# A change to a kernel

A Trainium2 kernel in Tile. Each change is traced through the code before it is run; then its result is given, and at the end why.

## The inputs

The reference program's inputs, by name, type and shape:

~~~text
x: float32 [4, 256, 256]
itok_BxS_13_99985: int32 [4, 256]
ctx_2048: float32 [4, 256, 256]
itok_BxS_0_1023: int32 [4, 256]
mask_BxSx4224_bf0: bool [4, 256, 528]
L0_ffn_gate_w: float32 [256, 768]
L0_ffn_up_w: float32 [256, 768]
L0_ffn_down_w: float32 [768, 256]
L0_ffn_gate_scale: float32 [768]
L0_ffn_up_scale: float32 [768]
L0_ffn_down_scale: float32 [256]
L1_ffn_w1: float32 [704, 256]
L1_ffn_w2: float32 [256, 704]
L1_ffn_w3: float32 [704, 256]
L2_xattn_wq: float32 [256, 256]
L2_xattn_wk: float32 [256, 256]
L2_xattn_wv: float32 [256, 256]
L2_xattn_wo: float32 [256, 256]
L2_ffn_gate_w: float32 [1024, 256]
L2_ffn_gate_b: float32 [1024]
L2_ffn_val_w: float32 [1024, 256]
L2_ffn_val_b: float32 [1024]
L2_ffn_out_w: float32 [256, 1024]
L2_ffn_out_b: float32 [256]
L3_xattn_W_kvc: float32 [256, 64]
L3_xattn_W_dq: float32 [256, 96]
L3_xattn_W_uq: float32 [96, 2048]
L3_xattn_W_qr: float32 [96, 1024]
L3_xattn_W_uk: float32 [64, 2048]
L3_xattn_W_kr: float32 [64, 64]
L3_xattn_W_uv: float32 [64, 2048]
L3_xattn_W_o: float32 [2048, 256]
L3_ffn_gate_w: float32 [256, 64]
L3_ffn_gate_proj_w: float32 [64, 256, 96]
L3_ffn_up_proj_w: float32 [64, 256, 96]
L3_ffn_down_proj_w: float32 [64, 96, 256]
~~~

## The kernel

This version passes the check below. Parts that the changes do not touch are left out, as marked.

~~~python
from contextlib import ExitStack
from functools import partial
import numpy as np
import concourse.bacc as bacc
import concourse.bass as bass
import concourse.tile as tile
from concourse import mybir
from concourse._compat import with_exitstack
from concourse.bass_utils import run_bass_kernel_spmd
from concourse.masks import make_identity
F32 = mybir.dt.float32
BF16 = mybir.dt.bfloat16
I32 = mybir.dt.int32
AF = mybir.ActivationFunctionType
ALU = mybir.AluOpType
AX = mybir.AxisListType
P = 128
B, S, D = 4, 256, 256
NTOK = B * S
NT = NTOK // P
CH = 512
NCH = NTOK // CH
TPC = CH // P
LN_EPS = 1e-5
QEPS = 1e-5
ROUND = 1.5 * 2.0**23
E0, VOCAB_PER_E0 = 4, 12500 // 4
I0 = 768
H1, DH1 = 8, 32
I1 = 704
I2 = 1024
H3, HD3, R3, QC3, KVC3, LOOKBACK = 16, 128, 64, 96, 64, 8
NEG = 1e30
E3, I3, K3 = 64, 96, 8
ORDERED = {mybir.EngineType.PE, mybir.EngineType.DVE, mybir.EngineType.Activation,
           mybir.EngineType.Pool}
GROUP, WEIGHTS, FIRST = 4, 6, 2
AHEAD = 6
BOUND = (48, 48, 56, 58, E3, E3, E3, E3)
LOADS = ((0, 1), (2,), (3,), (4, 5), (6, 7))
ON_PE = (3, 4, 5, 6, 7)
CAP = 192
HALF = P // 2
RPP = 2 * CAP // P
NROWS = E3 * CAP
NPAIR = NTOK * K3
NSTAGE = 9
HX = 7
HW = D + 1
def chunks_of(n):
    return [(i, min(P, n - i)) for i in range(0, n, P)]
PE, DVE, ACT, POOL, SP = "PE", "DVE", "ACT", "POOL", "SP"
REACH = 0.06
LAST, GAP = {PE: 0.12, ACT: 0.09, DVE: 0.05}, {POOL: 0.04}
NA2, NA4 = 18, 6
LANES = (3, 2)
LATER = 20.0
PULL, SKEW = 0.00368, 28.0
DUE = dict(x0=0.0, f0=50.0, x1=70.0, f1=100.0, x2=140.0, f2=190.0, q3=140.0, h3=260.0, t3=240.0)
DUE_WEIGHTS = dict(fp8=80.0, f1=170.0, p2=330.0, f2=160.0, win=250.0, kv=240.0, p3=200.0)
class Buf:
    def __init__(self, ap=None, role=None, slot=None, ready=None):
        self.ap, self.role, self.slot, self.ready, self.used = ap, role, slot, ready, 0.0
    def __getitem__(self, key):
        return self.ap[key]
class Op:
    def __init__(self, engine, us, reads=(), writes=(), new=(), func=None, kb=0):
        self.engine, self.us, self.reads, self.writes = engine, us, reads, writes
        self.new, self.func, self.kb = new, func, kb
class Join:
    def __init__(self, threads):
        self.threads = threads
class Thread:
    def __init__(self, gen, due):
        self.gen, self.due, self.done, self.request = gen, due, False, None
class Flow:
    def __init__(self):
        self.free = dict.fromkeys((PE, DVE, ACT, POOL, SP), 0.0)
        self.func, self.dma = None, 0.0
        self.roles, self.makers, self.threads, self.parts = {}, {}, [], {}
    def role(self, name, n, make=None):
        self.roles[name], self.makers[name] = [0.0] * n, make
    def part(self, name, role, n):
        self.parts[name] = role, n
    def slots(self, name):
        role, n = self.parts.get(name, (name, None))
        return self.roles[role][:n]
    def go(self, gen, due=0.0):
        th = Thread(gen, due)
        self.threads.append(th)
        self.resume(th, None)
        return th
    def resume(self, th, value):
        try:
            th.request = th.gen.send(value)
            while isinstance(th.request, float):
                th.due, th.request = th.request, th.gen.send(None)
        except StopIteration:
            th.done = True
            self.threads.remove(th)
    def release(self, *bufs):
        for b in bufs:
            self.roles[b.role][b.slot] = max(b.used, b.ready or 0.0)
    def start(self, op):
        t = self.free.get(op.engine, 0.0)
        for b in op.reads:
            if b.ready is None:
                return None
            t = max(t, b.ready)
        for b in op.writes:
            t = max(t, b.used, b.ready or 0.0)
        need = {}
        for spec in op.new:
            need[spec[0]] = need.get(spec[0], 0) + 1
        for name, n in need.items():
            times = sorted(x for x in self.slots(name) if x is not None)
            if len(times) < n:
                return None
            t = max(t, times[n - 1])
        return t
    def take(self, spec):
        name, args = spec[0], spec[1:]
        k = min((x, k) for k, x in enumerate(self.slots(name)) if x is not None)[1]
        name = self.parts.get(name, (name,))[0]
        self.roles[name][k] = None
        make = self.makers[name]
        return Buf(make(k, *args) if make else None, name, k)
    def run(self):
        while self.threads:
            best = None
            for th in list(self.threads):
                q = th.request
                if isinstance(q, Join):
                    if all(x.done for x in q.threads):
                        self.resume(th, None)
                        best = None
                        break
                    continue
                t = self.start(q)
                if t is None:
                    continue
                swap = 1.3 if q.func and q.func != self.func else 0.0
                key = (t + swap + PULL * th.due, th.due)
                if best is None or key < best[0]:
                    best = key, th, t, swap
            else:
                if best is None:
                    raise RuntimeError(self.roles, [
                        (th.gen.__name__, getattr(th.request, "engine", "join"),
                         [s[0] for s in getattr(th.request, "new", ())]) for th in self.threads
                    ])
                _, th, t, swap = best
                op = th.request
                if op.func:
                    self.func = op.func
                end = t + swap + op.us
                whole = end
                if op.engine:
                    self.free[op.engine] = end + GAP.get(op.engine, 0.0)
                    whole += REACH + LAST.get(op.engine, 0.0)
                if op.kb:
                    self.dma = max(self.dma, end) + op.kb / 250.0
                    whole = self.dma + 2.0
                got = [self.take(spec) for spec in op.new]
                for b in op.reads:
                    b.used = max(b.used, whole)
                for b in list(op.writes) + got:
                    b.used, b.ready = max(b.used, whole), whole
                self.resume(th, got[0] if len(got) == 1 else got)
    @property
    def now(self):
        return max(self.free.values())
@with_exitstack
def model(ctx: ExitStack, tc: tile.TileContext, a: dict, out: bass.AP):
    nc = tc.nc
    PSUM = bass.MemoryType.PSUM
    const = ctx.enter_context(tc.tile_pool(name="const", bufs=1))
    small = ctx.enter_context(tc.tile_pool(name="small", bufs=6))
    dram = ctx.enter_context(tc.tile_pool(name="dram", bufs=1, space=bass.MemoryType.DRAM))
    before_experts = ExitStack()
    early = ctx.enter_context(tc.tile_pool(name="early", bufs=1))
    stage = before_experts.enter_context(tc.tile_pool(name="stage", bufs=1))
    acts = before_experts.enter_context(tc.tile_pool(name="acts", bufs=1))
    banks = before_experts.enter_context(tc.tile_pool(name="banks", bufs=1, space=PSUM))
    def scal(n, name):
        return small.tile([P, n], F32, tag=f"s{n}", name=name)
    def held(pool, shape, name, dtype=F32):
        return pool.tile(shape, dtype, tag=name, name=name)
    xb = [held(const, [P, 2, D], f"x{b}") for b in range(B)]
    def x_t(t):
        return xb[t // 2][:, t % 2, :]
    ident = held(const, [P, P], "ident")
    make_identity(nc, ident)
    identb = held(const, [P, P], "identb", BF16)
    nc.vector.tensor_copy(identb, ident)
    ones = held(const, [P, P], "ones")
    nc.gpsimd.memset(ones, 1.0)
    mhalf = held(const, [P, 1], "mhalf")
    nc.gpsimd.memset(mhalf, -0.5)
    rnd = held(const, [P, 2], "rnd")
    nc.gpsimd.memset(rnd[:, 0:1], ROUND)
    nc.gpsimd.memset(rnd[:, 1:2], -ROUND)
    order_of = held(const, [P, max(NT * E3, 2 * HW)], "order")
    nc.gpsimd.memset(order_of, 0.0)
    order = order_of[:, : NT * E3].rearrange("p (t e) -> p t e", t=NT)
    blank, blank_row = order_of[:, :HW], order_of[:, HW : 2 * HW]
    nc.gpsimd.memset(blank_row[:, D : D + 1].bitcast(I32), NPAIR)
    hs = dram.tile([NROWS, HW], F32, tag="hs", name="hs")
    yd = dram.tile([NPAIR, D], F32, tag="yd", name="yd")
    ctxT = held(early, [P, 2, NTOK], "ctxT")
    cx = held(early, [P, NT, D], "cx")
    ids = held(const, [P, 2 * NT], "ids", I32)
    idf = held(const, [P, 2 * NT], "idf")
    emask = held(early, [P, E0, NT], "emask")
    sc0 = held(early, [P, 12], "sc0")
    dsc0 = held(early, [P, D], "dsc0")
    b2o = held(early, [P, D], "b2o")
    q1_both = held(early, [P, 2, 2 * I1], "q1", BF16)
    q1 = [q1_both[:, k, :] for k in range(2)]
    q12 = held(early, [P, 2 * RPP * HW], "q12", BF16)
    q2 = [held(early, [P, 2 * I2], f"q2{k}", BF16) for k in range(3)]
    means = held(early, [P, 8], "means")
    wmask = held(early, [P, NT, S], "wmask", BF16)
    kvc = held(const, [P, NT, KVC3], "kvc")
    kpos = held(early, [P, S], "kpos")
    mid = held(early, [P, NT], "mid")
    lower, upper = slice(0, KVC3), slice(KVC3, P)
    w3 = {
        "w3_dq": held(const, [P, 2, QC3], "w3_dq"),
        "w3_kvc": held(const, [P, 2, 2, KVC3], "w3_kvc"),
        "w3_kr": held(const, [KVC3, 2, R3], "w3_kr"),
        "w3_krot": held(const, [KVC3, 2, R3], "w3_krot"),
    }
    rope = held(const, [P, 2, S], "rope")
    wrot3 = held(const, [QC3, H3 * R3], "wrot3")
    gate3 = held(const, [P, 2, E3], "gate3")
    tri = held(const, [P, P], "tri", BF16)
    nc.gpsimd.memset(tri, 1.0)
    nc.gpsimd.affine_select(
        out=tri, in_=tri, pattern=[[1, P]], compare_op=ALU.is_gt, fill=0.0, base=0,
        channel_multiplier=-1,
    )
    onesb = held(const, [P, P], "onesb", BF16)
    nc.gpsimd.memset(onesb, 1.0)
    first_i = held(const, [P, E3], "first_i", I32)
    nc.gpsimd.iota(first_i, pattern=[[-CAP, E3]], base=NROWS, channel_multiplier=0)
    first = held(const, [P, E3], "first")
    nc.vector.tensor_copy(first, first_i)
    sel = held(const, [P, NT, E3], "sel", BF16)
    lgs = q1_both.rearrange("p k i -> p (k i)")[:, 2 * RPP * HW : 2 * RPP * HW + 2 * NT * E3]
    lgs = lgs.bitcast(F32).rearrange("p (t e) -> p t e", t=NT)
    tops = held(const, [P, NT, 2 * K3], "tops")
    rstds = held(const, [P, NT], "rstds")
    slots = held(const, [P, NT, K3], "slots", I32)
    over = held(const, [P, NT], "over")
    bound = held(const, [P, K3], "bound")
    for j in range(K3):
        nc.gpsimd.memset(bound[:, j : j + 1], float(NROWS - BOUND[j] * CAP))
    choice_w = held(const, [P, NT, K3], "choice_w")
    tick = held(const, [1, 1], "tick")
    nc.sync.dma_start(ids, a["ids"])
    for b in range(2):
        nc.sync.dma_start(xb[b], a["x"][b].rearrange("(h p) d -> p h d", p=P))
        for e in (2 * b, 2 * b + 1):
            cols = slice(e * S, (e + 1) * S)
            nc.scalar.dma_start(
                ctxT[:, :, cols], a["ctxT"][:, cols].rearrange("(c p) r -> p c r", p=P)
            )
    for b in range(2, B):
        nc.sync.dma_start(xb[b], a["x"][b].rearrange("(h p) d -> p h d", p=P))
    nc.vector.tensor_copy(idf, ids)
    seg = idf[:, NT:]
    below = scal(NT, "below0")
    odd = held(early, [P, 2, NT], "odd")
    nc.vector.tensor_scalar(
        odd[:, 0, :], idf[:, :NT], float((E0 - 1) * VOCAB_PER_E0), 1.0 / (P + 1), ALU.is_lt, ALU.mult
    )
    nc.vector.tensor_scalar(below, seg, 0.0, None, ALU.is_lt)
    nc.vector.scalar_tensor_tensor(odd[:, 1, :], seg, float(P - 1), below, ALU.is_gt, ALU.add)
    ps = banks.tile([P, 2, NT], F32, tag="bank0", name="ps_far")
    nc.tensor.matmul(ps, ones, odd, start=True, stop=True)
    n_odd = scal(1, "n_odd")
    nc.vector.tensor_reduce(n_odd, ps, AX.XY, ALU.add)
    far_i = small.tile([P, 1], I32, tag="far_i", name="far_i", bufs=1)
    nc.vector.tensor_scalar(far_i, n_odd, 1.0 - 0.5 / (P + 1), None, ALU.is_gt)
    few = held(early, [P, NT], "few")
    nc.vector.tensor_scalar(few, idf[:, :NT], float((E0 - 1) * VOCAB_PER_E0), None, ALU.is_lt)
    kpos_i = held(early, [P, S], "kpos_i", I32)
    nc.gpsimd.iota(kpos_i, pattern=[[1, S]], base=0, channel_multiplier=0)
    nc.gpsimd.tensor_copy(kpos, kpos_i)
    nc.gpsimd.tensor_scalar(mid, seg, LOOKBACK / 2.0, None, ALU.subtract)
    for e in range(E0):
        lo, hi = float(e * VOCAB_PER_E0), float((e + 1) * VOCAB_PER_E0)
        m = emask[:, e, :]
        if e == 0:
            nc.vector.tensor_scalar(m, idf[:, :NT], hi, None, ALU.is_lt)
        elif e == E0 - 1:
            nc.vector.tensor_scalar(m, idf[:, :NT], lo, None, ALU.is_ge)
        else:
            below = scal(NT, "below")
            nc.vector.tensor_scalar(below, idf[:, :NT], hi, None, ALU.is_lt)
            nc.vector.scalar_tensor_tensor(m, idf[:, :NT], lo, below, ALU.is_ge, ALU.mult)
    def expert_parts(gu, dn):
        return (
            gu.rearrange("p (e c i) -> p e c i", e=GROUP, c=2), dn.rearrange("p (e d) -> p e d", e=GROUP)
        )
    def expert_sources(k):
        es = slice(k * GROUP, (k + 1) * GROUP)
        return a["w3_gu"][:, es, :, :], a["w3_dn"][:, es, :]
    first_weights = [
        (expert_parts(v[:, : GROUP * 4 * I3], q2[k].bitcast(F32)[:I3, : GROUP * D]), k)
        for k, v in enumerate(
            (cx.rearrange("p t d -> p (t d)"), ctxT.rearrange("p c r -> p (c r)"))
        )
    ]
    readers = []
    puts = [[] for _ in range(K3)]
    def needs(ld, group, wanted, reason):
        for w in wanted:
            tc.add_manual_dep(
                ld.ins, w.name,
                mybir.DependencyInfo(mybir.DependencyClass.Sync, mybir.DependencyReason.DATA),
                reason=reason,
            )
        tc.declare_no_dep(ld.ins, group=group, keep=wanted + readers, reason=reason)
        tc.add_to_no_dep_group(group, ld.ins)
        readers.append(ld.ins)
    hbs = {
        p: v[:, : 2 * RPP * HW].bitcast(F32).rearrange("p (j d) -> p j d", j=RPP)
        for p, v in enumerate(
            (q2[2], q1_both.rearrange("p k i -> p (k i)"), q12, wmask.rearrange("p t s -> p (t s)"))
        )
    }
    in_early = len(hbs)
    def fill_rows(p, since):
        rows = hs[2 * p * CAP : 2 * (p + 1) * CAP, :].rearrange("(e r) d -> r e d", e=2)
        wanted = [i for n, js in zip(since, puts[: 2 * p + 2]) for i in js[n:]]
        for dst, source in (
            (hbs[p][:, ::2, :], rows[:P]),
            (hbs[p][:HALF, 1, :], rows[P:, 0]),
            (hbs[p][HALF:, 1, :], rows[P:, 1]),
        ):
            needs(nc.sync.dma_start(dst, source), "put", wanted, "rows of these choices alone")
    def layers(nk):
        flow = Flow()
        go, release = flow.go, flow.release
        def due(b, stage):
            return DUE[stage] + SKEW * b
        def maker(pool, tag):
            return lambda k, shape, name, dtype=F32: pool.tile(
                shape, dtype, tag=f"{tag}{k}", name=name
            )
        def stage_tile(k, name):
            return stage.tile([P, K3 * HW], F32, tag=f"stg{k}", name=name)
        flow.role("bank", 8, maker(banks, "bank"))
        flow.role("a2", NA2, maker(acts, "a2"))
        flow.role("a4", NA4, maker(acts, "a4"))
        flow.role("sc", 32, maker(acts, "sc"))
        flow.role("stg", NSTAGE, stage_tile)
        flow.part("hx", "stg", HX)
        flow.role("lane", LANES[0])
        flow.role("lane3", LANES[1])
        def bank(shape, name):
            return ("bank", shape, name)
        def a2(shape, name, dtype=F32):
            return ("a2", shape, name, dtype)
        def a4(shape, name):
            return ("a4", shape, name)
        def sc(name):
            return ("sc", [P, 16], name)
        X = [Buf(ready=3.0 + t) for t in range(NT)]
        CT = [Buf(ready=5.0 + b) for b in range(B)]
        CX, SC0, DSC0 = (Buf() for _ in range(3))
        CX4 = [Buf() for _ in range(B)]
        FP8 = [[Buf() for _ in range(3)] for _ in range(3)]
        MEAN1, MEAN12, MEAN2, MEAN22 = (Buf() for _ in range(4))
        B2, B2O = Buf(), Buf()
        MVO, GC2 = Buf(), [Buf() for _ in range(B)]
        loads = {}
        W3K, ROPE, WROT, GATE3, GATE3C = (Buf() for _ in range(5))
        WQ3, BO3 = Buf(), Buf()
        KEYS3 = [Buf() for _ in range(B)]
        WIN = [Buf() for _ in range(NT)]
        SEL = [Buf() for _ in range(NT)]
        def chunked(t, c):
            return t.rearrange("p (c i) -> p c i", c=c)
        def parts_of(name, c):
            return a[name].rearrange("(c p) i -> p c i", p=P)
        def loader():
            def fill(name, b):
                l = loads[name]
                l.ap, l.role, l.slot, l.ready, l.used = b.ap, b.role, b.slot, b.ready, b.used
            def put(buf, queue, kb, *pairs):
                engine = SP if queue is nc.sync else ACT
                yield Op(engine, 0.06 * len(pairs), (), (buf,), kb=kb)
                for dst, source in pairs:
                    queue.dma_start(dst, source)
            def stage_in(name, kb, pairs):
                b = yield Op(SP, 0.06, new=[("stg", name)], kb=kb)
                for dst, source in pairs(b.ap):
                    nc.sync.dma_start(dst, source)
                fill(name, b)
            def simple(name, c):
                return lambda t: [(chunked(t[:, : c * a[name].shape[1]], c), parts_of(name, c))]
            yield from stage_in("w0_gate", 768, simple("w0_gate", 2))
            yield from stage_in("w0_up", 768, simple("w0_up", 2))
            yield from put(SC0, nc.sync, 6, (sc0, a["w0_scales"]))
            yield from put(DSC0, nc.sync, 128, (dsc0, a["w0_dscale"].partition_broadcast(P)))
            yield from stage_in("w0_down", 768, simple("w0_down", 6))
            yield from put(CX, nc.sync, 1024, (cx, a["ctx"].rearrange("b (h p) d -> p (b h) d", p=P)))
            yield from stage_in("w1_1", 704, simple("w1_1", 2))
            yield from stage_in("w1_3", 704, simple("w1_3", 2))
            yield from stage_in(
                "w1_2", 704,
                lambda t: [
                    (chunked(t[:, : 5 * D], 5), a["w1_2"][: 5 * P].rearrange("(c p) d -> p c d", p=P)),
                    (t[: I1 - 5 * P, 5 * D : 6 * D], a["w1_2"][5 * P :]),
                ],
            )
            yield from stage_in(
                "w2_all", 1024,
                lambda t: [
                    (t[:, : 8 * D].rearrange("p (w c e) -> p w c e", w=4, c=2)[:, k], parts_of(name, 2))
                    for k, name in enumerate(("w2_q", "w2_k", "w2_v", "w2_o"))
                ],
            )
            b = yield Op(None, 0.0, new=[("stg", "mvo")])
            fill("mvo", b)
            yield from put(
                Buf(), nc.sync, 8192,
                (
                    yd[:, :].rearrange("(p j) d -> p j d", p=P),
                    blank[:, :D].unsqueeze(1).to_broadcast([P, NPAIR // P, D]),
                ),
            )
            yield from put(
                Buf(), nc.sync, 12384,
                (
                    hs[:, :].rearrange("(p j) d -> p j d", p=P),
                    blank_row.unsqueeze(1).to_broadcast([P, NROWS // P, HW]),
                ),
            )
            for name, c in (("w2_gate", 2), ("w2_val", 2), ("w2_out", 8)):
                yield from stage_in(name, 1024, simple(name, c))
            yield from stage_in(
                "b2", 1024,
                lambda t: [
                    (t[:, k * I2 : (k + 1) * I2], a[name].partition_broadcast(P))
                    for k, name in enumerate(("b2_gate", "b2_val"))
                ],
            )
            yield from put(B2O, nc.sync, 128, (b2o, a["b2_out"].partition_broadcast(P)))
            yield from put(
                W3K, nc.sync, 300,
                *[(w3["w3_kvc"][:, :, i, :], parts_of("w3_kvc", 2)) for i in range(2)],
                *[(w3[n][:, i, :], a[n]) for n in ("w3_kr", "w3_krot") for i in range(2)],
                (w3["w3_dq"], parts_of("w3_dq", 2)),
            )
# ... lines 459 to 517 left out
        def fp8_weights():
            for o in range(0, 2 * I0, CH):
                for k in range(2):
                    yield from fp8_piece(loads[("w0_gate", "w0_up")[k]], FP8[k][o // CH], o, CH)
            for o in range(0, 6 * D, CH):
                yield from fp8_piece(loads["w0_down"], FP8[2][o // CH], o, CH)
# ... lines 524 to 561 left out
        def halves(q):
            def parts(t):
                n = q.shape[1] // 2
                return [(t[:, k * n : (k + 1) * n], q[:, k * n : (k + 1) * n]) for k in range(2)]
            return parts
        def parts12(t):
            p = I1 - 5 * P
            return [(t[:, : 5 * D], q12[:, : 5 * D]), (t[:p, 5 * D : 6 * D], q12[:p, 5 * D : 6 * D])]
        Q1 = [Buf(), Buf(), Buf()]
        Q2 = [Buf(), Buf(), Buf()]
        def ffn1_weights():
            yield from ternary(halves(q1[0]), loads["w1_1"], I1 * D, 0, Q1[0])
            yield from ternary(halves(q1[1]), loads["w1_3"], I1 * D, 1, Q1[1])
            yield from ternary(parts12, loads["w1_2"], I1 * D, 2, Q1[2])
        def ffn2_weights():
            for k, name in enumerate(("w2_gate", "w2_val", "w2_out")):
                yield from ternary(halves(q2[k]), loads[name], I2 * D, 3 + k, Q2[k])
        def scaled_context():
            for b in range(B):
                yield Op(POOL, 1.6, (CX,), (CX4[b],))
                v = cx[:, 2 * b : 2 * b + 2, :]
                nc.gpsimd.tensor_scalar(v, v, DH1**-0.5, None, ALU.mult)
        def product(dst, done, lhs, rhs, scale, reads):
            ps = yield Op(PE, 1.72, reads, new=[bank([P, 2, S], "ps_p2")])
            for c in range(2):
                for k in range(2):
                    nc.tensor.matmul(
                        ps.ap[:, c, :], lhs[:, k, c * P : (c + 1) * P], rhs[:, k, :],
                        start=k == 0, stop=k == 1,
                    )
            yield Op(ACT, 0.51, (ps,), (done,))
            nc.scalar.activation(dst, ps.ap, AF.Copy, scale=scale)
            release(ps)
        def w2(k):
            w = loads["w2_all"].ap[:, 2 * k * D : 2 * (k + 1) * D]
            return w.rearrange("p (c e) -> p c e", c=2)
        def mvo_of(k):
            return loads["mvo"].ap[:, k * 2 * S : (k + 1) * 2 * S].rearrange("p (c e) -> p c e", c=2)
        def products2():
            yield Op(None, 0.0, (loads["mvo"], loads["w2_all"]))
            for k, scale in ((0, D**-0.5), (1, 1.0)):
                yield from product(
                    mvo_of(k), MVO, w2(2 * k), w2(2 * k + 1), scale, (loads["w2_all"],)
                )
        def context2(b):
            gc = yield Op(None, 0.0, (loads["w2_all"],), new=[a4([P, 2, 2, S], "gc2")])
            keys = ctxT[:, :, b * S : (b + 1) * S]
            reads, done = (loads["w2_all"], CT[b]), Buf()
            yield from product(gc[:, 0], done, w2(0), keys, D**-0.5, reads)
            yield from product(gc[:, 1], done, keys, w2(3), 1.0, reads)
            g = GC2[b]
            g.ap, g.role, g.slot, g.ready, g.used = gc.ap, gc.role, gc.slot, done.ready, done.used
        def centred_gate():
            ps = yield Op(PE, 0.4, (GATE3,), new=[bank([P, E3], "ps_gm")])
            for dc in range(2):
                nc.tensor.matmul(ps.ap, ones, gate3[:, dc, :], start=dc == 0, stop=dc == 1)
            yield Op(DVE, 0.5, (ps,), (GATE3C,))
            for dc in range(2):
                nc.vector.scalar_tensor_tensor(
                    gate3[:, dc, :], ps.ap, -1.0 / D, gate3[:, dc, :], ALU.mult, ALU.add
                )
            release(ps)
        def windows():
            for t in range(NT):
                d = yield Op(POOL, 1.0, new=[a2([P, S], "d")])
                nc.gpsimd.tensor_scalar(d.ap, kpos, mid[:, t : t + 1], None, ALU.subtract)
                yield Op(POOL, 0.63, (d,), (d,))
                nc.gpsimd.tensor_mul(d.ap, d.ap, d.ap)
                yield Op(POOL, 1.05, (d,), (WIN[t],))
                nc.gpsimd.tensor_scalar(
                    wmask[:, t, :], d.ap, LOOKBACK**2 / 4.0, -NEG, ALU.is_gt, ALU.mult
                )
                release(d)
        def latent_steps(dst, ps, done):
            yield Op(ACT, 0.68, (ps,), (done,))
            nc.scalar.copy(dst[lower, 0], ps.ap[lower])
            nc.scalar.copy(dst[upper, 1], ps.ap[upper])
        def products3():
# ... lines 640 to 643 left out
            W = Buf()
# ... lines 645 to 677 left out
        def keys_values():
            yield Op(None, 0.0, (loads["keys3"],))
            keys3 = loads["keys3"].ap[:, : 2 * NTOK].rearrange("p (i s) -> p i s", i=2)
            for b in range(B):
                cols = slice(b * S, (b + 1) * S)
                K = Buf()
# ... lines 684 to 735 left out
        def norm_turned(b, dst, o):
            h = yield Op(None, 0.0, new=[a2([P, 2, D], "h")])
            yield from norms((2 * b, 2 * b + 1), h)
            ps = yield Op(PE, 0.5, (h,), new=[bank([P, 2, S], "tp_h")])
            for k in range(2):
                for dc in range(2):
                    nc.tensor.transpose(
                        ps.ap[:, dc, k * P : (k + 1) * P], h[:, k, dc * P : (dc + 1) * P], ident
                    )
            yield Op(ACT, 0.51, (ps,), (dst,))
            nc.scalar.copy(dst[:, :, o : o + S], ps.ap)
            release(h, ps)
        def add_to_x(t, y, ps):
            yield Op(DVE, 0.39, (ps,), (X[t],))
            nc.vector.tensor_add(x_t(t), y, x_t(t))
        def ctx_rows(dc, b, o, n):
            return ctxT[:, dc, b * S + o : b * S + o + n]
# ... lines 753 to 783 left out
        def turned(h, dst, o):
            ps = yield Op(PE, 0.5, (h,), new=[bank([P, 2, S], "tp_h")])
            for k in range(2):
                for dc in range(2):
                    nc.tensor.transpose(
                        ps.ap[:, dc, k * P : (k + 1) * P], h[:, k, dc * P : (dc + 1) * P], ident
                    )
            yield Op(ACT, 0.51, (ps,), (dst,))
            nc.scalar.copy(dst[:, :, o : o + S], ps.ap)
            release(ps)
        def few_normed(b, hT):
            h = yield Op(None, 0.0, new=[a2([P, 2, D], "h")])
            yield from norms((2 * b, 2 * b + 1), h)
            n = few_h[b]
            n.ap, n.role, n.slot, n.ready, n.used = h.ap, h.role, h.slot, h.ready, h.used
            yield from turned(n, hT, b % 2 * S)
# ... lines 800 to 887 left out
        def chunk_turned(c, at):
            hT = yield Op(None, 0.0, new=[a4([P, 2, CH], "hT")])
            yield Join([go(norm_turned(2 * c + k, hT, k * S), at) for k in range(2)])
            return hT
# ... lines 892 to 938 left out
        def last_use(key, *names):
            uses[key] -= 1
            if not uses[key]:
                for name in names:
                    loads[name].used = max(loads[name].used, flow.now)
                    release(loads[name])
# ... lines 945 to 1130 left out
        def first_experts():
            yield Join([keys_thread])
            for parts, k in first_weights:
                yield Op(SP, 0.12, (), (CX, *CT, *Q2), kb=1152)
                for dst, source in zip(parts, expert_sources(k)):
                    nc.sync.dma_start(dst, source)
        waiting = [2] * B
        before = [len(js) for js in puts]
        PUT = [Buf() for _ in range(K3)]
        def first_rows():
            for p in range(in_early - 1):
                yield Op(SP, 0.06, PUT[2 * p : 2 * p + 2], kb=386)
                fill_rows(p, before)
        def token_tile(t):
            b = t // 2
            at = due(b, "x1") + 5.0 * (t % 2)
            yield at
            yield from attention1(t, at)
            if t % 2 == 0:
                go(context2(b), due(b, "x2") - 10.0)
            yield due(b, "f1") + 5.0 * (t % 2)
            yield from ffn1(t)
            waiting[b] -= 1
            if not waiting[b]:
                go(batch(b), due(b, "x2"))
# ... lines 1156 to 1308 left out
        def qv(q):
            return q.ap[:, : H3 // 2 * S].rearrange("p (h s) -> p h s", h=H3 // 2)
# ... lines 1311 to 1376 left out
        def tile3(t, q, lane, left):
# ... lines 1378 to 1395 left out
            go(normed_rows(t, hx, rows, row_data), at)
            hT, rest = w[:, :D].rearrange("p (c r) -> p c r", c=2), w[:, D : D + E3]
            ok, v, top = w[:, D + E3 : D + 2 * E3], order[:, t, :], tops[:, t, :]
            tp = yield Op(PE, 0.27, (X[t],), new=[bank([P, 2, P], "tp_h")])
            for dc in range(2):
# ... lines 1401 to 1403 left out
            release(tp)
            lps = yield Op(PE, 0.45, (w, GATE3C), new=[bank([P, E3], "ps_l")])
            for dc in range(2):
                nc.tensor.matmul(lps.ap, hT[:, dc, :], gate3[:, dc, :], start=dc == 0, stop=dc == 1)
# ... lines 1408 to 1410 left out
            nc.vector.tensor_tensor(sel[:, t, :], rest, lps.ap, ALU.not_equal)
            ps = yield Op(PE, 0.06 * (t + 1), SEL[: t + 1], new=[bank([P, E3], "ps_pos")])
            for u in range(t + 1):
                nc.tensor.matmul(
# ... lines 1415 to 1417 left out
            yield Op(DVE, 0.85, (ps, SEL[t]), (places,))
            nc.vector.scalar_tensor_tensor(ok, pos, float(CAP), sel[:, t, :], ALU.is_lt, ALU.mult)
            nc.vector.tensor_sub(v, first, pos)
            nc.vector.tensor_mul(v, v, ok)
            nc.vector.max(top[:, K3:], v)
            nc.vector.tensor_scalar(
                slots[:, t, :], top[:, K3:], -1.0, float(NROWS), ALU.mult, ALU.add
            )
            release(ps)
# ... lines 1427 to 1453 left out
        def scatter(t, hx, rows, row_data, places, at):
            for j in range(K3):
# ... lines 1456 to 1458 left out
                put = nc.gpsimd.indirect_dma_start(
                    out=hs[:, :],
                    out_offset=bass.IndirectOffsetOnAxis(ap=slots[:, t, j : j + 1], axis=0),
                    in_=rows[:, j, :], in_offset=None, bounds_check=NROWS - 1, oob_is_err=False,
                )
                tc.declare_no_dep(put.ins, group="put", reason="distinct rows")
# ... lines 1465 to 1470 left out
        def attention3(b):
            lane = yield Op(None, 0.0, new=[("lane3",)])
            q = yield Op(None, 0.0, new=[("stg", "q0"), ("stg", "q1")])
            yield from queries3(b, q)
            left = [2]
            for k in range(2):
                go(tile3(2 * b + k, q, lane, left), due(b, "h3") + 15.0 * k)
        with tc.manual_schedule(engines=ORDERED | {mybir.EngineType.SP}):
# ... lines 1479 to 1501 left out
    psum = ctx.enter_context(tc.tile_pool(name="psum", bufs=2, space=PSUM))
    def ps_mm(shape, name):
        return psum.tile(shape, F32, tag="mm", name=name, bufs=4)
    def ps_tp(shape, name, dtype=F32):
        return psum.tile(shape, dtype, tag="tp", name=name, bufs=2)
    def ps_acc(shape, name):
        return psum.tile(shape, F32, tag="acc", name=name, bufs=2)
    def layernorm(t, pool, bufs):
        st = small.tile([P, 6], F32, tag="bst", name="bst")
        nc.vector.bn_stats(st, x_t(t))
        mv = scal(2, "mv")
        nc.vector.bn_aggr(mv, st)
        rstd = scal(1, "rstd")
        nc.vector.tensor_scalar(rstd, mv[:, 1:2], LN_EPS, None, ALU.add)
        nc.gpsimd.tensor_tensor(rstd, rstd, mhalf, ALU.pow)
        h = pool.tile([P, D], F32, tag="h", name="h", bufs=bufs)
        nc.vector.tensor_scalar(h, x_t(t), mv[:, 0:1], rstd, ALU.subtract, ALU.mult)
        return h
    def add_to_x(t, y):
        nc.vector.tensor_add(x_t(t), y, x_t(t))
    moe = ctx.enter_context(tc.tile_pool(name="moe", bufs=2, reuse_waits="tile"))
    def moe_tile(shape, tag, bufs):
        return moe.tile(shape, F32, tag=tag, name=tag, bufs=bufs)
# ... lines 1525 to 1527 left out
    def load_weights(k):
        wt = wts.pop() if wts else moe_tile([P, GROUP * (4 * I3 + D)], "wt", WEIGHTS)
        parts = expert_parts(wt[:, : GROUP * 4 * I3], wt[:I3, GROUP * 4 * I3 :])
        for dst, source in zip(parts, expert_sources(k)):
            nc.sync.dma_start(dst, source)
        weights.append(parts)
    def load_rows(p):
        if p not in hbs:
            hbs[p] = moe_tile([P, RPP, HW], "hb", AHEAD)
        fill_rows(p, [0] * K3)
# ... lines 1538 to 1540 left out
    left_i = small.tile([P, 1], I32, tag="left_i", name="left_i", bufs=1)
    def wide(v):
        return v.unsqueeze(2).to_broadcast([P, NT, E3])
    with tc.manual_schedule(engines=ORDERED):
        nc.vector.tensor_tensor(
            late, tops[:, :, K3:], bound.unsqueeze(1).to_broadcast([P, NT, K3]), ALU.is_le
        )
        nc.vector.tensor_reduce(over, late, AX.X, ALU.max)
        ps = ps_acc([P, NT], "ps_over")
        nc.tensor.matmul(ps, ones, over, start=True, stop=True)
        nc.scalar.activation(by_tile, ps, AF.Copy, accum_out=left)
# ... lines 1552 to 1561 left out
    with tc.If(rv > 0):
        rwo = held(moe, [P, NT, E3], "rwo")
        nc.vector.tensor_mul(rwo, lgs, wide(part))
        hTs = [moe_tile([P, 2, CH], "hT_left", 2) for _ in range(NCH)]
        for t in range(NT):
# ... lines 1567 to 1570 left out
            nc.scalar.copy(hTs[t // TPC][:, :, t % TPC * P : (t % TPC + 1) * P], tp)
        with tc.For_i(0, E3, 1) as e:
            dn = moe_tile([I3, D], "dn_left", 1)
            nc.sync.dma_start(dn, a["w3_dn"][:, bass.ds(e, 1), :].rearrange("p e d -> p (e d)"))
# ... lines 1575 to 1594 left out
    silu = small.tile([P, 1], F32, tag="silu", name="silu", bufs=1)
    eqs = moe_tile([P, K3, E3], "eqs", 1)
    backs, gats = [], {}
    n_pairs = E3 // 2
    def choice_weights(t):
        top = tops[:, t, K3:].unsqueeze(2).to_broadcast([P, K3, E3])
        every = lambda v: v[:, t, :].unsqueeze(1).to_broadcast([P, K3, E3])
        nc.vector.tensor_tensor(eqs, every(order), top, ALU.is_equal)
        nc.vector.tensor_mul(eqs, eqs, every(lgs))
        nc.vector.tensor_reduce(choice_w[:, t, :], eqs, AX.X, ALU.add)
    def rows_turned(p):
        hb, hbT = hbs[p], moe_tile([P, 2, RPP * P], "hbT", 2)
        tps = [ps_tp([P, RPP * P], "tp_hb") for _ in range(2)]
        for dc, tp in enumerate(tps):
            for j in range(RPP):
                nc.tensor.transpose(tp[:, j * P : (j + 1) * P], hb[:, j, dc * P : (dc + 1) * P], ident)
        nc.scalar.copy(hbT[:, 0], tps[0])
        nc.vector.tensor_copy(hbT[:, 1], tps[1])
        return hbT
# ... lines 1614 to 1636 left out
    def result(t, j):
        gs = gats[j]
        n = NT // len(gs)
        return gs[t // n][:, t % n, j - min(js for js in LOADS if j in js)[0], :]
    def add_result(t, j):
        nc.vector.scalar_tensor_tensor(
            x_t(t), result(t, j), choice_w[:, t, j : j + 1], x_t(t), ALU.mult, ALU.add
        )
    def sum_result(y, t, j):
        nc.tensor.matmul(
            y, diag[:, t // 2, j - ON_PE[0], :], result(t, j), start=j == ON_PE[0], stop=j == ON_PE[-1]
        )
    loaded = {}
    for js in LOADS:
        last = max(min(BOUND[j] - 1, E3 - K3 + j) // 2 for j in js)
        loaded[last] = js
        if js == LOADS[0]:
# ... lines 1654 to 1658 left out
    lower, upper = slice(0, HALF), slice(HALF, P)
    mine = (slice(0, CAP), slice(CAP, 2 * CAP))
    whole = (slice(0, P), slice(HALF, CAP))
    rest = (slice(P, CAP), slice(0, HALF))
    def main_sums(p, act, dn):
        y = ps_acc([P, 2, D], "ps_y")
        for i in range(2):
            nc.tensor.matmul(y[:, i], act[:, i, whole[i]], dn[:, i], start=True, stop=True)
        return y
    def rest_sums(p, act, dn):
        y = ps_acc([P, D], "ps_r")
        for i, c in enumerate((lower, upper)):
            nc.tensor.matmul(y[c], act[:, i, rest[i]], dn[:, i], start=True, stop=True)
        return y
    def put_results(p, yb):
        for j in (0, 2, 1):
            put = nc.gpsimd.indirect_dma_start(
                out=yd[:, :],
                out_offset=bass.IndirectOffsetOnAxis(
                    ap=hbs[p][:, j, D : D + 1].bitcast(I32), axis=0
                ),
                in_=yb[:, j, :], in_offset=None, bounds_check=NPAIR - 1, oob_is_err=False,
            )
            tc.declare_no_dep(put.ins, group="back", reason="distinct rows")
            tc.add_to_no_dep_group("back", put.ins)
            backs.append(put.ins)
    def beside(p):
# ... lines 1686 to 1694 left out
        k = FIRST + 3 + p if p < WEIGHTS - 3 else p // 2 + WEIGHTS if p % 2 and p > 3 else 0
        if k and k < E3 // GROUP:
            load_weights(k)
        if p in loaded:
# ... lines 1699 to 1701 left out
    def experts():
# ... lines 1703 to 1709 left out
        before = None
        for p in range(n_pairs + 1):
            if p < n_pairs:
                e = 2 * p % GROUP
                gu, dn = (v[:, e : e + 2] for v in weights[2 * p // GROUP])
                ps = ps_mm([P, 2, CAP], "ps_gu")
                for i in range(2):
                    for dc in range(2):
                        nc.tensor.matmul(
                            ps[:, i], gu[:, i, dc, :P], hbT[:, dc, mine[i]], start=dc == 0, stop=dc == 1
                        )
                g = moe_tile([I3, 2, CAP], "g4", 2)
                nc.scalar.activation(g, ps[:I3], AF.Silu)
                own = hbT
                if p + 1 < n_pairs:
                    hbT = rows_turned(p + 1)
                act = moe_tile([I3, 2, CAP], "act3", 2)
                nc.vector.tensor_mul(act[HALF:], ps[I3:], g[HALF:])
            if p > 0:
# ... lines 1729 to 1732 left out
            if p < n_pairs:
                pu = ps_mm([P, CAP], "ps_u3")
                for dc in range(2):
                    for i, c in enumerate((lower, upper)):
# ... lines 1737 to 1748 left out
        def store(t):
            nc.scalar.dma_start(out[t // 2, t % 2 * P : (t % 2 + 1) * P, :], x_t(t))
# ... lines 1751 to 1764 left out
    with tc.manual_schedule(engines=ORDERED | {mybir.EngineType.SP}):
        experts()
        sums()
def rope_tables():
    half = R3 // 2
    inv = (1.0 / np.float32(10000.0) ** (np.arange(half, dtype=np.float32) / np.float32(half)))
    ang = np.arange(S, dtype=np.float32)[None, :] * inv.astype(np.float32)[:, None]
    cos, sin = np.cos(ang), np.sin(ang)
    return np.stack(
        [np.concatenate([cos, cos]), np.concatenate([-sin, sin])], axis=1
    ).astype(np.float32)
def halves_swapped(w, n):
    r, c = w.shape
    return w.reshape(r, c // n, 2, n // 2)[:, :, ::-1].reshape(r, c)
def by_head_transposed(w, n_heads):
    return w.reshape(w.shape[0], n_heads, -1).transpose(2, 1, 0)
def inner_columns(gu):
    gate, up = gu
    return np.concatenate([gate, up[..., HALF:], up[..., :HALF]], axis=-1)
def laid_out(i):
# ... lines 1785 to 1787 left out
    arrays = {
# ... lines 1789 to 1820 left out
        "w3_gate": i["L3_ffn_gate_w"],
        "w3_gu": inner_columns(gu).reshape(E3, 2, P, 2 * I3).transpose(2, 0, 1, 3),
        "w3_dn": i["L3_ffn_down_proj_w"].transpose(1, 0, 2),
        "rope": rope_tables(),
    }
    return {k: np.ascontiguousarray(v) for k, v in arrays.items()}
def kernel(**inputs):
# ... lines 1828 to 1830 left out
    for name, v in arrays.items():
        in_map[f"in_{name}"] = v
        aps[name] = nc.dram_tensor(
            f"in_{name}", v.shape, mybir.dt.from_np(v.dtype), kind="ExternalInput"
        ).ap()
    out = nc.dram_tensor("out", (B, S, D), F32, kind="ExternalOutput").ap()
# ... lines 1837 to 1841 left out
~~~

## The check

Each version is built for the chip and then run in the instruction-level simulator with its race detector on. The run must end, and the outputs must be finite and agree with the reference within bounds. A version can fail by a data race, a semaphore race, a deadlock, NaN or inf, wrong values, a read of memory that it has not written, or a refusal by the build. The simulator fills memory that was never written with NaN and refuses most reads of bytes that still belong to an earlier tile. Tile gives a tile its slot at its first write; tiles of one tag take their slots in the order in which the code first writes them, while other ready work may be reordered; a deadlock over slots is found when the kernel is built.

## Change 1, to the kernel above

~~~diff
--- before.py
+++ after.py
@@ -36,7 +36,7 @@
            mybir.EngineType.Pool}
 GROUP, WEIGHTS, FIRST = 4, 6, 2
 AHEAD = 6
-BOUND = (48, 48, 56, 58, E3, E3, E3, E3)
+BOUND = (30, 40, 56, 58, E3, E3, E3, E3)
 LOADS = ((0, 1), (2,), (3,), (4, 5), (6, 7))
 ON_PE = (3, 4, 5, 6, 7)
 CAP = 192
~~~

### Trace

1. The diff has one hunk. `BOUND` goes from `(48, 48, 56, 58, ...)` to `(30, 40, 56, 58, ...)`. It feeds the memsets of `bound` (columns 0 and 1), and `last` and `loaded`, which set when results of choices 0 and 1 are loaded from `yd`. No tag, shape, PSUM bank or pool size is altered.

2. What a bound compares. `first` is NROWS - 192e, with NROWS = 64·192 = 12288. `v` is `first - pos`, masked by `ok`. `nc.vector.max(top[:, K3:], v)` sorts descending, so column j holds the choice with the j-th smallest expert index. `bound` was 12288 - 9216 = 3072 for columns 0 and 1. It becomes 12288 - 5760 = 6528 and 12288 - 7680 = 4608. These are exact in fp32 and positive. `ALU.is_le` marks column 0 late for expert >= 30 and column 1 late for expert >= 40. With pos = 0 at expert 40, top = 4608, which is late; expert 39 with pos 191 gives 4609, not late.

3. Load points by hand. j=0: min(29, 56)//2 = 14. j=1: min(39, 57)//2 = 19. The group `(0, 1)` takes the maximum, 19, where it was 23. The others stay: (2,) at 27, (3,) at 28, (4,5) at max(30, 30) = 30, (6,7) at max(31, 31) = 31. The keys 19, 27, 28, 30, 31 are distinct, so no group overwrites another in `loaded`.

4. Does an unmarked token lose a result? Pair 19 covers experts 38 and 39. Unmarked column 0 is at most expert 29 and unmarked column 1 at most 39, so their results belong to pairs 0..19. The cutoff agrees with the load point. A load that waits for `backs` through pair 19 has every unmarked row. The body of `load_results` is left out.

5. Does the earlier load collide with weight loading? In `beside(p)`, odd p above 3 gives k = p//2 + 6: p=7 gives 9, p=17 gives 14, p=19 gives 15, p=21 gives 16, which is refused by `k < E3 // GROUP`. The last weight load, k=15, is at p=19, and `load_weights(k)` stands before `if p in loaded`. So the result load still follows every weight load in program order. The buffers of the result load are in left-out lines, so a slot cycle cannot be shown.

6. How many tokens become late? For random routing, the smallest of 8 from 64 being >= 30 has chance C(34,8)/C(64,8), about 0.0041, roughly four of 1024 tokens. The second smallest being >= 40 has about 0.0033, roughly three tokens. Under 48 the second case was about 0.00013, or 0.13 tokens. The fallback probably runs now where it probably did not before.

7. Does the fallback cover them? `nc.vector.tensor_reduce(over, late, AX.X, ALU.max)` marks the whole token, the ones matmul totals the marks, and `with tc.If(rv > 0)` takes `rwo` = `lgs` times `wide(part)` through a loop over all 64 experts. This path recomputes the token whichever column was late. Lines 1552 to 1561, which form `part` and the flag, are left out; no printed line makes it depend on the number of late tokens.

8. Can a late token's rows race? Scatter precedes the mark, so its row in `hs` still carries its pair index and `put_results` still writes `yd`. With column 1 at expert 40, pair 20 puts its row after the load at pair 19. Puts sit in group "back", declared "distinct rows", so Tile need not order them with that load. The Trainium skill's DMA page says DMAs are ordered only by completion semaphores. This overlap is possible with late tokens; `load_results`, which would fix the load's waits, is left out. The question stays open as a risk.

9. Can that read bring NaN? `yd` is filled from `blank` beforehand, so a row read early is zero or a finite result. If the marked token's main weight is removed, either value is harmless; that removal is not printed.

10. Does row loading change? `fill_rows` uses `puts[: 2 * p + 2]`, from the exact fact that the j-th smallest index is at least j. `BOUND` does not enter.

11. Weighing. Mark and load point move together from one constant, and the weight queue ends exactly at p=19. The riskiest access is the load of choices 0 and 1 beside the puts of pairs 20 and up; the value side is closed by `ALU.is_le` with the `If` path, the ordering side only in part. The forecast is a pass, with a data race as the leading alternative.

Verdict before the run: it passes the check (chance of passing: 57 in 100).

### Result

The version failed with a data race.

~~~text
RaceCondition: Single-core race (core 0)
READ(yd_97) without proper synchronization with prior op WRITE(yd_97) that updates DMASW7_49 to 256, but this READ only waited on DMASW7_49 >= 240. Both are SDMA packets (numbered per (queue, engine) ring, over the whole run, in the order their producers registered them): prior is packet #127 on SWDGE queue 0 (qPoolDynamic) engine 15; current is packets on HWDGE queue of SP (qSPDynamicHW) engines 0,1,2,3,4,5,6,7,8,9,10,11,12,13,14,15 (#282 on engine 0): different DMA queues, and nothing but a waited semaphore orders packets across queues. Remedy: wait the earlier DMA's semaphore before issuing [cut]
Prior Instruction I-12136 :  PL DMACopy wait:S[Activation_49]>=684 out=[dt.float32@yd_97_set:[[256, 8192], [1, 256]]] in=[dt.float32@yb_12117_set:[[768, 128], [1, 256]], dt.int32@hb_11826_set+256:[[771, 128], [1, 1]], R[Pool_val_8191_12134]] queue=qPoolDynamic mode=Copy oob_is_err=False cce_op=AluOpType.bypass single_packet=False ant_dge_precooked=False  update:S[DMASW7_49]+=16
Current Instruction I-12044 :  SP DMACopy wait:S[PE_49]>=2562 out=[dt.float32@wt_12043_set:[[2560, 128], [512, 4], [1, 512]]] in=[dt.float32@yd_97_set:[[2048, 128], [262144, 4], [1, 512]]] queue=qSPDynamicHW mode=Copy oob_is_err=True cce_op=AluOpType.bypass single_packet=False ant_dge_precooked=True  update:S[DMAHW0_49]+=16
~~~

## Trying a fix

Step 8 found it. The READ, I-12044 on SP, loads choices 0 and 1 of `yd`; the WRITE, I-12136 on PL, is a later put through `hb`. It raises DMASW7_49 to 256; the load awaits 240. The remedy text is cut. Marked choices must never be put.

~~~diff
--- before.py
+++ after.py
@@ -1421,4 +1421,6 @@
             nc.vector.tensor_mul(v, v, ok)
             nc.vector.max(top[:, K3:], v)
+            nc.vector.tensor_tensor(choice_w[:, t, :], top[:, K3:], bound, ALU.is_gt)
+            nc.vector.tensor_mul(top[:, K3:], top[:, K3:], choice_w[:, t, :])
             nc.vector.tensor_scalar(
                 slots[:, t, :], top[:, K3:], -1.0, float(NROWS), ALU.mult, ALU.add
~~~

A marked choice gets top 0 and slot NROWS, which `bounds_check` drops; its `hs` row keeps index NPAIR, so no late put reaches `yd`, whose row stays zero. `ALU.is_le` still marks the token, since 0 is at most every bound. `choice_w` is rewritten by `choice_weights`, so no space is added. Risks are left-out readers of `top` or `choice_w`, and the fallback. They weigh less than the closed race. Chance of passing: 83 in 100.

The patched version passed the check.

The pass confirms that the race is gone and that the values stay within bounds; the patched version was not run on a chip. The patch cures the fault: rows of marked choices no longer reach `yd`, with no wait added and the new bounds and load point kept. It covers all columns whose bound is below `E3`. "Marked choices must never be put" is too strong: a load that waited for those puts would also be ordered.

## Why change 1 failed

The message gives the rule: nothing but a waited semaphore orders packets across queues. The DMA page of the Trainium skill agrees. "distinct rows" is true of puts against each other, not of a put against a load. The body of `load_results` is left out, so how the load was freed from an order with the later puts is inferred; the message shows only that no wait covered this put. Before the change the data likely protected the load, which stood after pair 23; an expert of 48 or more in column 0 or 1 would have met the same overlap. On a chip the read is unordered too. Whether the bytes matter is not run; likely they are discarded.

The trace in hindsight. Step 8 named the right pair of accesses, then left it as "a risk". Steps 4 and 7 had answered the value question: an unmarked token has its results, and a marked one is recomputed. Step 11 granted that the ordering side was closed only in part, and still forecast a pass. In the failing version nothing printed stops a late token's put: `put_results` issues three puts for a pair with the indices carried in `hbs[p]`, with no test of `late`. The patched version stops it earlier, at the slots.

Step 6 supplied the missing half. About three tokens were expected with a second choice of 40 or more, against 0.13 for 48. Each such token has a `yd` row inside the region loaded after pair 19 and written later. Joined to step 8, that made a real overlap very likely. The numbers of steps 2, 3, 5 and 6 hold.

To carry over. When a constant moves a load ahead of later indirect writes, count the rows that those writes still put into the loaded region. A fallback that recomputes the values does not order the accesses.
